# Value-projection bias moved out of the attention loop and merged with the output-projection bias into one precomputed row

A Trainium2 kernel in raw Bass, reviewed for correctness before it was run.

## The reference

~~~python
import numpy as np
import jax
import jax.numpy as jnp
def _softmax(x, axis=-1):
    return jax.nn.softmax(x, axis=axis)
def _gelu(x):
    return jax.nn.gelu(x, approximate=True)
def _silu(x):
    return jax.nn.silu(x)
def _sigmoid(x):
    return jax.nn.sigmoid(x)
def _layernorm(x, axis=-1, eps=1e-05):
    m = jnp.mean(x, axis=axis, keepdims=True)
    v = jnp.var(x, axis=axis, keepdims=True)
    return (x - m) / jnp.sqrt(v + eps)
def _scatter_add(tgt, idx, src, axis=0):
    return tgt.at[idx].add(src)
def _segment_sum(src, seg, n):
    return jax.ops.segment_sum(src, seg, n)
kernel_name = 'mk_seq_postln_d1_jaxref_r8_b9e803'
def setup_inputs(seed: int=0):
    np.random.seed(seed)
    _w = jnp.asarray
    def _L0_attn_setup():
        import math
        import jax, jax.numpy as jnp
        import numpy as np
        NUM_HEADS = 16
        HEAD_SIZE = 64
        HIDDEN = 128
        ROPE_BASE = 10000.0
        def _rope_cos_sin(seq_len, dim, dtype):
            inv_freq = 1.0 / ROPE_BASE ** (jnp.arange(0, dim, 2, dtype=jnp.float32) / dim)
            t = jnp.arange(seq_len, dtype=jnp.float32)
            freqs = jnp.einsum('s,d->sd', t, inv_freq)
            emb = jnp.concatenate([freqs, freqs], axis=-1)
            return (jnp.cos(emb).astype(dtype), jnp.sin(emb).astype(dtype))
        def _rotate_half(x):
            half = x.shape[-1] // 2
            return jnp.concatenate([-x[..., half:], x[..., :half]], axis=-1)
        def _apply_rope(q, k):
            cos, sin = _rope_cos_sin(q.shape[-2], q.shape[-1], q.dtype)
            q = q * cos + _rotate_half(q) * sin
            k = k * cos + _rotate_half(k) * sin
            return (q, k)
        key = jax.random.key(seed)
        ks = jax.random.split(key, 9)
        B, S = (2, 512)
        dt = jnp.bfloat16
        lim_in = 1.0 / math.sqrt(HIDDEN)
        inp = {'input_embeds': jax.random.normal(ks[0], (B, S, HIDDEN), dtype=dt), 'Wq': jax.random.uniform(ks[1], (NUM_HEADS * HEAD_SIZE, HIDDEN), dtype=dt, minval=-lim_in, maxval=lim_in), 'bq': jnp.zeros((NUM_HEADS * HEAD_SIZE,), dtype=dt), 'Wk': jax.random.uniform(ks[2], (NUM_HEADS * HEAD_SIZE, HIDDEN), dtype=dt, minval=-lim_in, maxval=lim_in), 'bk': jnp.zeros((NUM_HEADS * HEAD_SIZE,), dtype=dt), 'Wv': jax.random.uniform(ks[3], (NUM_HEADS * HEAD_SIZE, HIDDEN), dtype=dt, minval=-lim_in, maxval=lim_in), 'bv': jnp.zeros((NUM_HEADS * HEAD_SIZE,), dtype=dt), 'Wo': jax.random.uniform(ks[4], (HIDDEN, NUM_HEADS * HEAD_SIZE), dtype=dt, minval=-lim_in, maxval=lim_in), 'bo': jnp.zeros((HIDDEN,), dtype=dt)}
        return inp
    _L0_attn_in = _L0_attn_setup()
    def _L0_ffn_setup():
        import jax, jax.numpy as jnp
        import numpy as np
        N_EXPERTS = 8
        TOP_K = 2
        D_MODEL = 128
        HIDDEN = 512
        ROUTED_H = 128
        BATCH, SEQ = (2, 512)
        key = jax.random.key(seed)
        ks = jax.random.split(key, 8)
        std = 0.02
        return {'x': jax.random.normal(ks[0], (BATCH, SEQ, D_MODEL), dtype=jnp.float32), 'w12': std * jax.random.normal(ks[1], (N_EXPERTS, 2 * ROUTED_H, D_MODEL), dtype=jnp.float32), 'w3': std * jax.random.normal(ks[2], (N_EXPERTS, D_MODEL, ROUTED_H), dtype=jnp.float32), 'shared_w1': std * jax.random.normal(ks[3], (HIDDEN, D_MODEL), dtype=jnp.float32), 'shared_w2': std * jax.random.normal(ks[4], (HIDDEN, D_MODEL), dtype=jnp.float32), 'shared_w3': std * jax.random.normal(ks[5], (D_MODEL, HIDDEN), dtype=jnp.float32), 'router_w': std * jax.random.normal(ks[6], (N_EXPERTS, D_MODEL), dtype=jnp.float32), 'expert_bias': jnp.zeros((N_EXPERTS,), dtype=jnp.float32)}
    _L0_ffn_in = _L0_ffn_setup()
    _d = {'L0_attn_input_embeds': _L0_attn_in['input_embeds'], 'L0_attn_Wq': _L0_attn_in['Wq'], 'L0_attn_bq': _L0_attn_in['bq'], 'L0_attn_Wk': _L0_attn_in['Wk'], 'L0_attn_bk': _L0_attn_in['bk'], 'L0_attn_Wv': _L0_attn_in['Wv'], 'L0_attn_bv': _L0_attn_in['bv'], 'L0_attn_Wo': _L0_attn_in['Wo'], 'L0_attn_bo': _L0_attn_in['bo'], 'L0_ffn_w12': _L0_ffn_in['w12'], 'L0_ffn_w3': _L0_ffn_in['w3'], 'L0_ffn_shared_w1': _L0_ffn_in['shared_w1'], 'L0_ffn_shared_w2': _L0_ffn_in['shared_w2'], 'L0_ffn_shared_w3': _L0_ffn_in['shared_w3'], 'L0_ffn_router_w': _L0_ffn_in['router_w'], 'L0_ffn_expert_bias': _L0_ffn_in['expert_bias']}
    _x0 = _d['L0_attn_input_embeds']
    _d['L0_attn_input_embeds'] = jax.random.normal(jax.random.fold_in(jax.random.key(seed), 1), (4, 1024, 128), dtype=_x0.dtype)
    del _x0
    return _d
def reference(L0_attn_input_embeds, L0_attn_Wq, L0_attn_bq, L0_attn_Wk, L0_attn_bk, L0_attn_Wv, L0_attn_bv, L0_attn_Wo, L0_attn_bo, L0_ffn_w12, L0_ffn_w3, L0_ffn_shared_w1, L0_ffn_shared_w2, L0_ffn_shared_w3, L0_ffn_router_w, L0_ffn_expert_bias):
    def _L0_attn_ref(input_embeds, Wq, bq, Wk, bk, Wv, bv, Wo, bo):
        import math
        import jax, jax.numpy as jnp
        import numpy as np
        NUM_HEADS = 16
        HEAD_SIZE = 64
        HIDDEN = 128
        ROPE_BASE = 10000.0
        def _rope_cos_sin(seq_len, dim, dtype):
            inv_freq = 1.0 / ROPE_BASE ** (jnp.arange(0, dim, 2, dtype=jnp.float32) / dim)
            t = jnp.arange(seq_len, dtype=jnp.float32)
            freqs = jnp.einsum('s,d->sd', t, inv_freq)
            emb = jnp.concatenate([freqs, freqs], axis=-1)
            return (jnp.cos(emb).astype(dtype), jnp.sin(emb).astype(dtype))
        def _rotate_half(x):
            half = x.shape[-1] // 2
            return jnp.concatenate([-x[..., half:], x[..., :half]], axis=-1)
        def _apply_rope(q, k):
            cos, sin = _rope_cos_sin(q.shape[-2], q.shape[-1], q.dtype)
            q = q * cos + _rotate_half(q) * sin
            k = k * cos + _rotate_half(k) * sin
            return (q, k)
        B, S, _ = input_embeds.shape
        q = input_embeds @ Wq.T + bq
        k = input_embeds @ Wk.T + bk
        v = input_embeds @ Wv.T + bv
        def split_heads(x):
            return x.reshape(B, S, NUM_HEADS, HEAD_SIZE).transpose(0, 2, 1, 3)
        q, k, v = (split_heads(q), split_heads(k), split_heads(v))
        q, k = _apply_rope(q, k)
        scale = 1.0 / math.sqrt(HEAD_SIZE)
        scores = jnp.einsum('bhqd,bhkd->bhqk', q, k) * scale
        attn = jax.nn.softmax(scores, axis=-1)
        out = jnp.einsum('bhqk,bhkd->bhqd', attn, v)
        out = out.transpose(0, 2, 1, 3).reshape(B, S, NUM_HEADS * HEAD_SIZE)
        return out @ Wo.T + bo
    def _L0_ffn_ref(x, w12, w3, shared_w1, shared_w2, shared_w3, router_w, expert_bias):
        import jax, jax.numpy as jnp
        import numpy as np
        N_EXPERTS = 8
        TOP_K = 2
        D_MODEL = 128
        HIDDEN = 512
        ROUTED_H = 128
        BATCH, SEQ = (2, 512)
        b, s, d = x.shape
        xf = x.reshape(-1, d)
        shared = jax.nn.silu(xf @ shared_w1.T) * (xf @ shared_w2.T) @ shared_w3.T
        scores = jax.nn.sigmoid(xf @ router_w.T)
        _, top_idx = jax.lax.top_k(scores + expert_bias, TOP_K)
        mask = jax.nn.one_hot(top_idx, N_EXPERTS, dtype=xf.dtype).sum(axis=-2)
        gates = scores * mask
        h12 = jnp.einsum('td,ehd->teh', xf, w12)
        h1, h2 = jnp.split(h12, 2, axis=-1)
        h = jax.nn.silu(h1) * h2 * gates[:, :, None]
        routed = jnp.einsum('teh,edh->td', h, w3)
        return (shared + routed).reshape(b, s, d)
    x = L0_attn_input_embeds
    x = _layernorm(x + _L0_attn_ref(x, L0_attn_Wq, L0_attn_bq, L0_attn_Wk, L0_attn_bk, L0_attn_Wv, L0_attn_bv, L0_attn_Wo, L0_attn_bo), axis=-1)
    x = _layernorm(x + _L0_ffn_ref(x, L0_ffn_w12, L0_ffn_w3, L0_ffn_shared_w1, L0_ffn_shared_w2, L0_ffn_shared_w3, L0_ffn_router_w, L0_ffn_expert_bias), axis=-1)
    return x
_drawn_inputs = setup_inputs
def setup_inputs(seed=0):
    import zlib
    import numpy as np
    out = dict(_drawn_inputs(seed))
    spreads = {'L0_attn_bq': (0.0, 0.8),
     'L0_attn_bk': (0.0, 0.8),
     'L0_attn_bv': (0.0, 0.1),
     'L0_attn_bo': (0.0, 0.1),
     'L0_ffn_expert_bias': (0.0, 0.8)}
    factors = {'L0_attn_Wq': 3.03,
     'L0_attn_Wk': 2.989,
     'L0_ffn_w12': 8.0,
     'L0_ffn_w3': 8.0,
     'L0_ffn_shared_w1': 4.851,
     'L0_ffn_shared_w2': 4.829,
     'L0_ffn_shared_w3': 4.841,
     'L0_ffn_router_w': 8.0}
    for name, (base, spread) in spreads.items():
        noise = np.random.default_rng([zlib.crc32(name.encode()), seed]).standard_normal(out[name].shape)
        drawn = base * np.exp(spread * noise) if base else spread * noise
        out[name] = jnp.asarray(drawn.astype(out[name].dtype))
    for name, factor in factors.items():
        out[name] = (out[name] * factor).astype(out[name].dtype)
    return out
~~~

## The kernel before

This version passed the check below.

Parts that the change does not touch are left out, as marked.

~~~python
from contextlib import ExitStack
import numpy as np
import concourse.bass as bass
from concourse import mybir
F32 = mybir.dt.float32
F32R = mybir.dt.float32r
BF16 = mybir.dt.bfloat16
ALU = mybir.AluOpType
ACT = mybir.ActivationFunctionType
AX = mybir.AxisListType
P = 128
NB, S, D = 4, 1024, 128
NH, DH = 16, 64
PAIRS = NH // 2
NT = NB * S // P
KT = S // P
NE, FH = 8, 128
NSH = 4
NBLK = NE + NSH
GT = 4
NG = NT // GT
EPS = 1e-5
LOWEST = 3e38
SCALE = DH ** -0.5
BODIES = NB * PAIRS // 2
LEAD = 12
PBUF = 8
HALF = 512
PRO_EVACS = 6
CHAIN = NE + 3
BODY_EVACS = 16
EVAC_AT = 0
PV_AT = {4: (0,), 5: (1, 2), 7: (3, 4, 5)}
PV_LATE = {1: (6, 7)}
ODD = ({0: ('q', 0), 2: ('q', 1), 4: ('k', 0), 5: ('k', 1), 10: ('m', 0)}, {2: ('v', 0), 4: ('v', 1), 10: ('m', 0)})
V_SLOT = 1
SC = 0
ORDER = ((0, 2, 1), (1, 0, 2))
def odd_products(t, last):
    kept = {kind: True for kind in "qkvm"}
    if last:
        kept["q"] = kept["k"] = False
        if t >= V_SLOT + 2 - 0 or t == 2:
            kept["v"] = False
        if t == 3:
            kept["v"] = kept["m"] = False
    return {s: x for s, x in ODD[t % 2].items() if kept[x[0]]}
def is_static(x):
    return isinstance(x, int)
def build(nc, a, out):
    ctx = ExitStack()
    with ctx:
        def sb(name, shape, dt):
            return ctx.enter_context(nc.sbuf_tensor(name, shape, dt))
        def sem(name):
            return ctx.enter_context(nc.semaphore(name))
        ARENA = NT * NH * DH
        arena = sb("arena", [P, ARENA + NH * DH], BF16)
        attn_t = arena[:, 0:ARENA].rearrange("p (t c) -> p t c", t=NT)
        arena_f = arena[:, 0:ARENA].bitcast(F32)
        hid = arena_f[:, 0:2 * NBLK * 512].rearrange("p (g c t) -> p g c t", g=2, c=NBLK)
        sum2 = arena_f[:, 2 * NBLK * 512:2 * NBLK * 512 + 2 * GT * D].rearrange("p (g t d) -> p g t d", g=2, t=GT)
        raw_rw = sb("raw_rw", [P, NE], F32)
        xT = sb("xT", [P, NB * S], BF16)
        x1 = xT[:].rearrange("p (t d) -> p t d", t=NT)
        xtok = sb("xtok", [P, NT, D], BF16)
        wqkv = sb("wqkv", [P, 3, NH * DH], BF16)
        wq, wk, wv = (wqkv[:, k, :] for k in range(3))
        bq = sb("bq", [P, PAIRS], BF16)
        bk = sb("bk", [P, PAIRS], BF16)
        bqf = sb("bqf", [P, PAIRS], F32)
        bkf = sb("bkf", [P, PAIRS], F32)
        bv = sb("bv", [1, NH * DH], BF16)
        bo = sb("bo", [1, D], BF16)
        wo = sb("wo", [P, PAIRS, D], BF16)
        w3 = wqkv[:].rearrange("p a n -> p (a n)").bitcast(F32).rearrange("p (b d) -> p b d", b=NBLK)
        w_hi = sb("w_hi", [P, 2 * NBLK, FH], F32R)
        w_lo = sb("w_lo", [P, 2 * NBLK, FH], F32R)
        rw = sb("rw", [P, 3, NE], BF16)
        rw_rest = sb("rw_rest", [P, 2, NE], F32)
        ebias = sb("ebias", [P, NE], F32)
        order = sb("order", [P, NE], F32)
        cos = sb("cos", [P, S], BF16)
        sin = sb("sin", [P, S], BF16)
        ident = sb("ident", [P, P], BF16)
        ones = sb("ones", [1, P], BF16)
        eps = sb("eps", [P, GT], F32)
        power = sb("power", [P, GT], F32)
        qk_aug = sb("qk_aug", [P, 2, 2, 2, S], BF16)
        q_aug, k_aug = qk_aug[:, :, :, 0, :], qk_aug[:, :, :, 1, :]
        qk_raw = sb("qk_raw", [P, 2, S], BF16)
        qk_swap = sb("qk_swap", [P, 2, S], BF16)
        qk_cos = sb("qk_cos", [P, 2, S], BF16)
        qk_rope = sb("qk_rope", [P, 2, S], BF16)
        vt = sb("vt", [P, 2, KT, 2, DH + 1], BF16)
        prob = sb("prob", [P, PBUF, HALF], BF16)
        nmax = sb("nmax", [P, 2, KT], F32)
        nmax_hl = sb("nmax_hl", [P, 2, 2 * KT], BF16)
        nmax_t = sb("nmax_t", [2 * KT, P], BF16)
        o_sum = sb("o_sum", [P, 2, KT, DH + 1], F32)
        recip = sb("recip", [P, 2, KT], F32)
        aug_f = qk_aug[:].rearrange("p a b k s -> p (a b k s)").bitcast(F32)
        raw_w = sb("raw_w", [P, 2 * NBLK, FH], F32)
        sum1 = sb("sum1", [P, GT, D], F32)
        attn_tr = qk_raw
        stat = sb("stat", [P, GT, 6], F32)
# ... lines 107 to 121 left out
        pS = ctx.enter_context(nc.psum_tensor("pS", [P, 2, 512], F32))
        pY = ctx.enter_context(nc.psum_tensor("pY", [P, 2, 512], F32))
        ring = ctx.enter_context(nc.psum_tensor("ring", [P, 2, 1024], F32))
        pY_all = pY[:].rearrange("p a n -> p (a n)")
        odd = pY[:, 1, :]
        o_view = pY[:, 0, 0:4 * (DH + 1)].rearrange("p (q c) -> p q c", q=4)
        projected = [pY[:, 0, 0:D], pY[:, 1, 0:D], pS[:, 1, 0:D], pY[:, 1, 0:D]]
        logits = pY[:, 0, D:D + NT * NE]
        odd_m = pY[0:2 * KT, 1, 0:P // 2].bitcast(BF16)
        ld_q = sem("ld_q")
        ld_qk = sem("ld_qk")
# ... lines 133 to 135 left out
        ld_b = sem("ld_b")
        ld_w3 = sem("ld_w3")
        ld_id = sem("ld_id")
        aug_zero = sem("aug_zero")
        memz = [sem("zeros_even"), sem("zeros_odd")]
        consts = sem("consts")
        bias_f = sem("bias_f")
        score_full = sem("score_full")
        max_done = sem("max_done")
        misc_full = sem("misc_full")
        misc_done = sem("misc_done")
        st_full = sem("st_full")
        exp_done = sem("exp_done")
        pv_done = sem("pv_done")
        rec_done = sem("rec_done")
        out_copied = sem("out_copied")
        scaled = sem("scaled")
        hi_done = sem("hi_done")
        hl_done = sem("hl_done")
        mrow_in = sem("mrow_in")
        swap_in = sem("swap_in")
        aug_in = sem("aug_in")
        bias_done = sem("bias_done")
        cos_done = sem("cos_done")
        sin_done = sem("sin_done")
        rope_done = sem("rope_done")
        rope0 = sem("rope0")
        w_split = sem("w_split")
        r_split = sem("r_split")
        tr_full = sem("tr_full")
        tr_done = sem("tr_done")
        y_full = sem("y_full")
        sum1_done = sem("sum1_done")
        stat_done = sem("stat_done")
        mv_done = sem("mv_done")
        rstd_done = sem("rstd_done")
        var_done = sem("var_done")
        shift_done = sem("shift_done")
        x1_done = sem("x1_done")
        x1t_full = sem("x1t_full")
        x1t_r = sem("x1t_r")
        x1t_b = sem("x1t_b")
        logit_full = sem("logit_full")
        eneg_done = sem("eneg_done")
        rt = sem("rt")
        h_full = sem("h_full")
        silu_done = sem("silu_done")
        hid_done = sem("hid_done")
        yp_full = sem("yp_full")
        ac = sem("ac")
        out_ready = sem("out_ready")
        stored = [sem("stored_even"), sem("stored_odd")]
        block = ctx.enter_context(nc.Block())
        BLOCKS = [(0, 64), (32, 96)]
        MROW = [32, 0]
        ZROW = 34
        @block.sync
        def _(sp):
            sp.dma_start(wq, a["wqT"]).then_inc(ld_q, 16)
            sp.dma_start(xT[:, 0:S], a["xT"][:, 0:S]).then_inc(ld_q, 16)
            sp.dma_start(bq[:], a["bqT"]).then_inc(ld_qk, 16)
            sp.dma_start(bk[:], a["bkT"]).then_inc(ld_qk, 16)
            sp.dma_start(wk, a["wkT"]).then_inc(ld_qk, 16)
            sp.dma_start(cos[:], a["cos"]).then_inc(ld_rope, 16)
            sp.dma_start(sin[:], a["sin"]).then_inc(ld_rope, 16)
            sp.dma_start(wv, a["wvT"]).then_inc(ld_v, 16)
            sp.dma_start(bv[:], a["bv"]).then_inc(ld_v, 16)
            sp.dma_start(ident[:], a["ident"]).then_inc(ld_id, 16)
            def swap():
                for r in range(2):
                    sp.dma_start(qk_swap[64 * r:64 * r + 64, :, :],
                                 qk_raw[64 - 64 * r:128 - 64 * r, :, :]).then_inc(swap_in, 16)
            def spread(par, old=True):
                for h in range(2):
                    for b in BLOCKS[h]:
# ... lines 211 to 221 left out
            sp.wait_ge(rope0, 8)
            spread(0, old=False)
            sp.dma_start(xT[:, S:], a["xT"][:, S:]).then_inc(ld_qk, 16)
            sp.wait_ge(bias_done, 2)
            swap()
            sp.wait_ge(misc_done, PRO_EVACS)
            maxima(0, 0)
            def load_later(t):
                part = slice(t * NBLK // 2, (t + 1) * NBLK // 2)
                sp.dma_start(raw_w[:, part, :], a["w_upT"][:, part, :]).then_inc(ld_w, 16)
                for to, name in ([(xtok, "xtok")], [(wo, "woT"), (bo, "bo")], [(raw_rw, "rwT"), (ebias, "ebias")],
                                 [(order, "order")])[t]:
                    sp.dma_start(to[:], a[name]).then_inc(ld_b, 16)
            def body(j, last=False):
                evacs = j * BODY_EVACS + PRO_EVACS
                for t in range(4):
# ... lines 238 to 249 left out
                    evacs = evacs + len(turns)
                    if t % 2 == 0 and not last:
                        sp.wait_ge(bias_done, n * 2 + 4)
                        swap()
                    if is_static(j) and j == 0:
                        load_later(t)
            body(0)
            with sp.Fori(1, BODIES - 1) as j:
                body(j)
            body(BODIES - 1, True)
            sp.wait_ge(misc_done, (BODIES - 1) * BODY_EVACS + PRO_EVACS + 5)
            sp.dma_start(w3, a["w_downT"]).then_inc(ld_w3, 16)
            for g in range(NG):
                sp.wait_ge(out_ready, g + 1)
                sp.dma_start(out[:, g * GT:(g + 1) * GT, :], sum2[:, g % 2, :, :]).then_inc(stored[g % 2], 16)
            for par in range(2):
                sp.wait_ge(stored[par], 16 * (NG // 2))
        @block.tensor
        def _(pe):
            def score_mm(r, par, h, q, half):
                mm = pe.matmul(ring[:, r, half * 512:half * 512 + 512], q_aug[:, par, h, q * P:q * P + P],
                               k_aug[:, par, h, half * 512:half * 512 + 512], start=True, stop=True)
                if half:
                    mm.then_inc(score_full, 1)
            def qk_mm(kind, half, n_b, n_p):
                w = wq if kind == "q" else wk
                pe.matmul(odd, w[:, bass.ts(n_p, P)], xT[:, bass.ds(n_b * S + half * 512, 512)],
                          start=True, stop=True).then_inc(misc_full, 1)
            def v_half(to, half, n_b, n_p):
                for k in range(4):
                    o = to[:, k * P:k * P + P]
                    pe.matmul(o, xT[:, bass.ds(n_b * S + half * 512 + k * P, P)], wv[:, bass.ts(n_p, P)],
                              start=True, stop=False, skip_group_check=True)
                    mm = pe.matmul(o, ones[:], bv[:, bass.ts(n_p, P)], start=False, stop=True,
                                   skip_group_check=True)
                return mm
            def v_mm(half, n_b, n_p):
                v_half(odd, half, n_b, n_p).then_inc(misc_full, 1)
            def max_tr(head_par):
                pe.transpose(odd_m, nmax_hl[:, head_par, :], ident[:]).then_inc(misc_full, 1)
            def pv_mm(par, h, qh, kt):
                for q in range(4):
                    mm = pe.matmul(o_view[:, q, :], prob[:, kt, q * P:q * P + P], vt[:, par, kt, h, :],
                                   start=(kt == 0 and q == 0), stop=(kt == KT - 1), skip_group_check=True)
                mm.then_inc(pv_done, 1)
            def qk_pro(kind, n_p, to):
                w = wq if kind == "q" else wk
                for half in range(2):
                    mm = pe.matmul(to[:, half * 512:half * 512 + 512], w[:, n_p * P:n_p * P + P],
                                   xT[:, half * 512:half * 512 + 512], start=True, stop=True)
                mm.then_inc(misc_full, 1)
            pe.wait_ge(ld_q, 32)
            qk_pro("q", 0, ring[:, 0, :])
            pe.wait_ge(ld_qk, 48)
            qk_pro("k", 0, ring[:, 1, :])
            pe.wait_ge(ld_v, 32)
            pe.wait_ge(consts, 1)
            for half in range(2):
                mm = v_half(pS[:, half, :], half, 0, 0)
            mm.then_inc(misc_full, 1)
            qk_pro("q", 1, pY_all)
            pe.wait_ge(misc_done, 1)
            qk_pro("k", 1, ring[:, 0, :])
            pe.wait_ge(misc_done, PRO_EVACS - 1)
            pe.wait_ge(aug_in, 64)
            for m in range(LEAD):
# ... lines 316 to 323 left out
            pe.wait_ge(ld_qk, 64)
            def body(j, last=False):
                evacs = j * BODY_EVACS + PRO_EVACS
                for t in range(4):
# ... lines 328 to 330 left out
                    for s in range(16):
# ... lines 332 to 338 left out
                        pe.matmul(pS[:, s % 2, :], k_aug[:, par, h, kt * P:kt * P + P],
                                  q_aug[:, par, h, qh * HALF:qh * HALF + HALF],
                                  start=True, stop=True).then_inc(st_full, 1)
                        def scores():
                            m = 8 * t + s // 2 + LEAD
# ... lines 344 to 368 left out
                                    max_tr((t + 1) % 2)
                                elif kind == "v":
                                    if t < 2:
                                        v_mm(half, j // 4, j % 4 * 2 + 1)
                                    else:
                                        v_mm(half, (j + 1) // 4, (j + 1) % 4 * 2)
                                else:
                                    qk_mm(kind, half, (j + 1) // 4, (j + 1) % 4 * 2 + t // 2)
                        for step in ORDER[s % 2]:
                            (scores, products, odd_product)[step]()
                if last:
                    for i, late in sorted(PV_LATE.items()):
                        pe.wait_ge(exp_done, g * 16 + 15 + i)
                        for k in late:
                            pv_mm(1, 1, 1, k)
            body(0)
            with pe.Fori(1, BODIES - 1) as j:
                body(j)
            body(BODIES - 1, True)
            pe.wait_ge(scaled, NH)
            pe.wait_ge(ld_b, 96)
            def b1_tr(T, r):
                for c in range(PAIRS):
                    mm = pe.matmul(ring[:, r, c * P:c * P + P], attn_t[:, T, c * P:c * P + P], ident[:],
                                   start=True, stop=True, skip_group_check=True)
                mm.then_inc(tr_full, 1)
            def b1_proj(u):
                o = projected[u]
                for c in range(PAIRS):
                    pe.matmul(o, attn_tr[:, u % 2, c * P:c * P + P], wo[:, c, :],
                              start=(c == 0), stop=False, skip_group_check=True)
                pe.matmul(o, ones[:], bo[:], start=False, stop=True, skip_group_check=True).then_inc(y_full, 1)
            pe.wait_ge(max_done, NB * NH * KT)
            pe.wait_ge(misc_done, (BODIES - 1) * BODY_EVACS + PRO_EVACS + 5)
            b1_tr(0, 0)
            def x1_tr():
                for u in range(GT):
                    mm = pe.matmul(pS[:, 0, u * P:u * P + P], x1[:, x1_at[0] * GT + u, :], ident[:],
                                   start=True, stop=True, skip_group_check=True)
                mm.then_inc(x1t_full, 1)
            x1_at = [0]
            def router(G):
                pe.wait_ge(x1t_b, G + 1)
                for u in range(GT):
                    for part in range(3):
                        mm = pe.matmul(pY[:, 0, bass.ds(D + (G * GT + u) * NE, NE)],
                                       x1Tb[:, u * P:u * P + P], rw[:, part, :],
                                       start=(part == 0), stop=(part == 2), skip_group_check=True)
                mm.then_inc(logit_full, 1)
            def b1_group(G, last=False):
                begin = is_static(G) and G == 0
                pe.wait_ge(scaled, NB * NH if last else ((G + 1) // 2 + 1) * NH)
                for u in range(GT):
                    T = G * GT + u
                    if not (last and u == GT - 1):
                        if not (begin and u == 0):
                            pe.wait_ge(tr_done, T)
                        b1_tr(T + 1, (u + 1) % 2)
                    if u == 2 and not begin:
                        pe.wait_ge(x1_done, G)
                        x1_at[0] = G - 1
                        x1_tr()
                    pe.wait_ge(tr_done, T + 1)
                    if u == 3:
                        pe.wait_ge(sum1_done, T - 1)
                        if not (is_static(G) and G < 2):
                            router(G - 2)
                    elif not begin:
                        pe.wait_ge(sum1_done, T - (1 if u == 1 else 3))
                    b1_proj(u)
            pe.wait_ge(r_split, 5)
            b1_group(0)
            b1_group(1)
            with pe.Fori(2, NG - 1) as G:
                b1_group(G)
            b1_group(NG - 1, True)
            pe.wait_ge(sum1_done, NT)
            router(NG - 2)
            pe.wait_ge(x1_done, NG)
            x1_at[0] = NG - 1
            x1_tr()
            router(NG - 1)
            pe.wait_ge(w_split, 2)
            pe.wait_ge(ld_w3, 16)
            pe.wait_ge(x1t_r, NG)
            pe.wait_ge(x1t_b, NG)
            pe.wait_ge(eneg_done, 1)
            pe.wait_ge(sum1_done, NT)
            Y = [pY[:, 0, :], pY[:, 1, :], ring[:, 1, 512:1024]]
            H = [(pS[:, 0, :], pS[:, 1, :]), (ring[:, 0, 0:512], ring[:, 0, 512:1024])]
            def ffn_up(G, c, first):
                i = G * NBLK + c
                for k in range(2):
                    if not (first and c < 2):
                        pe.wait_ge((silu_done, hid_done)[k], i - 1)
                    b = 2 * c + k
                    for part in range(2):
                        mm = pe.matmul(H[c % 2][k], (w_hi, w_lo)[part][:, b, :], x1T[:, bass.ts(G, 512)],
                                       start=(part == 0), stop=(part == 1))
                mm.then_inc(h_full, 1)
            def ffn_down(G, c, gp, first):
                u, part = c // 3, c % 3
                if not (first and u == 0):
                    pe.wait_ge(ac, (G * GT + u - 1) * CHAIN + (4, 8, 9)[part])
                for b in range(4):
                    blk = part * 4 + b
                    o = Y[part][:, b * D:b * D + D] if part < 2 else Y[2][:, 0:D]
                    mm = pe.matmul(o, hid[:, gp, blk, u * P:u * P + P], w3[:, blk, :],
                                   start=(part < 2 or b == 0), stop=(part < 2 or b == 3),
                                   skip_group_check=True)
                mm.then_inc(yp_full, 1)
            def ffn_group(G, gp, first=False, second=False):
                for c in range(NBLK):
                    ffn_up(G, c, first)
                    if not first:
                        if c == 0:
                            pe.wait_ge(hid_done, G * NBLK)
                        ffn_down(G - 1, c, 1 - gp, second)
            ffn_group(0, 0, True)
            ffn_group(1, 1, False, True)
            with pe.Fori(1, NG // 2) as i:
                ffn_group(i * 2, 0)
                ffn_group(i * 2 + 1, 1)
            pe.wait_ge(hid_done, NG * NBLK)
            for c in range(NBLK):
                ffn_down(NG - 1, c, 1, False)
        @block.vector
        def _(dve):
            def aug_ones(h):
                dve.memset(k_aug[MROW[h]:MROW[h] + 2, :, h, :], 1.0).then_inc(aug_zero, 1)
            dve.memset(qk_aug[:, 0].rearrange("p b k s -> p (b k s)").bitcast(F32), 0.0).then_inc(memz[0], 1)
            dve.memset(vt[:, :, :, :, DH:DH + 1], 1.0)
            dve.memset(ones[:], 1.0)
            dve.memset(eps[:], EPS)
            dve.memset(power[:], -0.5).then_inc(consts, 1)
# ... lines 504 to 525 left out
            def row_max(r, hp, q, count):
                dve.wait_ge(score_full, count)
                dve.tensor_reduce(nmax[:, hp, q:q + 1], ring[:, r, :], AX.X, ALU.max,
                                  negate=True).then_inc(max_done, 1)
            def split_max(hp, head):
                dve.wait_ge(max_done, head * 8 + 8)
                dve.tensor_copy(nmax_hl[:, hp, 0:KT], nmax[:, hp, :]).then_inc(hi_done, 1)
                dve.wait_ge(hi_done, head + 1)
                dve.tensor_tensor(nmax_hl[:, hp, KT:2 * KT], nmax[:, hp, :], nmax_hl[:, hp, 0:KT],
                                  ALU.subtract).then_inc(hl_done, 1)
            def copy_out(g, hp, half, first):
                dve.wait_ge(pv_done, g * 16 + half * 8 + 8)
# ... lines 538 to 540 left out
            def reciprocals(g, hp):
                dve.wait_ge(out_copied, g * 2 + 2)
                dve.reciprocal(recip[:, hp, :], o_sum[:, hp, :, DH]).then_inc(rec_done, 1)
            for m in range(LEAD):
                if m == KT:
                    split_max(0, 0)
                row_max(m % 2, m // 8, m % 8, m + 1)
            def body(j, last=False):
                for t in range(4):
                    g = j * 4 + t
                    begin = is_static(j) and j == 0 and t == 0
                    for u in range(KT):
                        m = 8 * t + u + LEAD
                        if not (last and m >= 32):
                            row_max(m % 2, (m // 8) % 2, m % 8, j * 32 + m + 1)
                        if u == 0 and not begin:
                            copy_out(g - 1, (t + 1) % 2, 1, False)
                        if u == 1 and not begin:
                            reciprocals(g - 1, (t + 1) % 2)
                        if u == 3 and not (last and t == 3):
                            split_max((t + 1) % 2, g + 1)
                        if u == 4:
                            copy_out(g, t % 2, 0, is_static(j) and g < 2)
                if last:
                    copy_out(g, 1, 1, False)
                    reciprocals(g, 1)
            body(0)
            with dve.Fori(1, BODIES - 1) as j:
                body(j)
            body(BODIES - 1, True)
            dve.wait_ge(ld_b, 96)
            dve.tensor_copy(rw[:, 0, :], raw_rw[:]).then_inc(r_split, 1)
            dve.wait_ge(r_split, 1)
            dve.tensor_tensor(rw_rest[:, 0, :], raw_rw[:], rw[:, 0, :], ALU.subtract).then_inc(r_split, 1)
            dve.wait_ge(r_split, 2)
            dve.tensor_copy(rw[:, 1, :], rw_rest[:, 0, :]).then_inc(r_split, 1)
            dve.wait_ge(r_split, 3)
            dve.tensor_tensor(rw_rest[:, 1, :], rw_rest[:, 0, :], rw[:, 1, :], ALU.subtract).then_inc(r_split, 1)
            dve.wait_ge(r_split, 4)
            dve.tensor_copy(rw[:, 2, :], rw_rest[:, 1, :]).then_inc(r_split, 1)
            def x1tb_evac(G):
                dve.wait_ge(x1t_r, G + 1)
                if not (is_static(G) and G == 0):
                    dve.wait_ge(logit_full, G)
                dve.tensor_copy(x1Tb[:, 0:512], pS[:, 0, :]).then_inc(x1t_b, 1)
            def moments(count):
                dve.wait_ge(stat_done, count * GT)
                dve.memset(spacer[:], 0.0)
                for u in range(GT):
                    ins = dve.bn_aggr(mv[:, u, :], stat[:, u, :])
                ins.then_inc(mv_done, 1)
            def shifts(count):
                dve.wait_ge(rstd_done, count)
                dve.scalar_tensor_tensor(shift[:], mv[:, :, 0], -1.0, rstd[:], ALU.mult,
                                         ALU.mult).then_inc(shift_done, 1)
                dve.wait_ge(shift_done, count)
            def b1_stat(G, u):
                dve.wait_ge(sum1_done, G * GT + u + 1)
                dve.bn_stats(stat[:, u, :], sum1[:, u, :]).then_inc(stat_done, 1)
            def b1_group(G):
                if not (is_static(G) and G == 0):
                    dve.wait_ge(x1_done, G)
                for u in range(GT):
                    dve.wait_ge(y_full, G * GT + u + 1)
                    dve.tensor_tensor(sum1[:, u, :], projected[u], xtok[:, G * GT + u, :],
                                      ALU.add).then_inc(sum1_done, 1)
                    if u:
                        b1_stat(G, u - 1)
                b1_stat(G, GT - 1)
                moments(G + 1)
                if not (is_static(G) and G == 0):
                    x1tb_evac(G - 1)
# ... lines 613 to 621 left out
            Y = [pY[:, 0, :], pY[:, 1, :], ring[:, 1, 512:1024]]
# ... lines 623 to 628 left out
            def down(G, c, gp, first):
                u, part = c // 3, c % 3
                T = G * GT + u
                n = T * CHAIN
                dve.wait_ge(yp_full, T * 3 + part + 1)
                if part < 2:
                    for b in range(4):
                        e = part * 4 + b
                        y, weight = Y[part][:, b * D:b * D + D], gate[:, T, e:e + 1]
                        if e > 1:
                            dve.wait_ge(ac, n + e - 1)
# ... lines 640 to 661 left out
            def finish(G, gp):
# ... lines 663 to 666 left out
                ins.then_inc(out_ready, 1)
            def group(G, gp, first=False, done=False):
                for c in range(NBLK):
                    up(G, c, gp)
# ... lines 671 to 706 left out
            group(1, 1)
            group(2, 0, done=True)
            group(3, 1, done=True)
            with dve.Fori(2, NG // 2) as i:
                group(i * 2, 0, done=True)
                group(i * 2 + 1, 1, done=True)
            finish(NG - 2, 0)
            for c in range(NBLK):
                down(NG - 1, c, 1, False)
            finish(NG - 1, 1)
        @block.scalar
        def _(act):
            def evac(kind, half, par):
                if kind == "m":
                    act.activation(nmax_t[:], odd_m, ACT.Copy).then_inc(misc_done, 1)
                elif kind == "v":
                    act.activation(vt[:, par, 4 * half:4 * half + 4, :, 0:DH],
                                   odd.rearrange("p (k h c) -> p k h c", k=4, h=2),
                                   ACT.Copy).then_inc(misc_done, 1)
# ... lines 726 to 733 left out
            act.wait_ge(consts, 1)
            act.activation(vt[:, 0, :, :, 0:DH], pS[:].rearrange("p a (k h c) -> p (a k) h c", k=4, h=2),
                           ACT.Copy).then_inc(misc_done, 1)
            act.wait_ge(misc_full, 4)
# ... lines 738 to 743 left out
            evac("m", 0, 0)
            def body(j, last=False):
                evacs = j * BODY_EVACS + PRO_EVACS
                for t in range(4):
# ... lines 748 to 770 left out
            with act.Fori(1, BODIES - 1) as j:
                body(j)
            body(BODIES - 1, True)
            act.wait_ge(cos_done, 2 * (NB * PAIRS - 1))
            act.wait_ge(swap_in, 32 * NB * PAIRS)
            def x1t_evac(G):
                act.wait_ge(x1t_full, G + 1)
                act.activation(x1T[:, bass.ts(G, 512)], pS[:, 0, :], ACT.Copy).then_inc(x1t_r, 1)
            def b1_group(G):
                for u in range(GT):
                    act.wait_ge(tr_full, G * GT + u + 1)
                    if not (is_static(G) and G == 0 and u < 2):
                        act.wait_ge(y_full, G * GT + u - 1)
                    act.activation(attn_tr[:, u % 2, :], ring[:, u % 2, :], ACT.Copy).then_inc(tr_done, 1)
                    if u == 3 and not (is_static(G) and G == 0):
# ... lines 786 to 794 left out
            H1 = [pS[:, 0, :], ring[:, 0, 0:512]]
            def group(G, first=False):
                for c in range(NBLK):
                    i = G * NBLK + c
# ... lines 799 to 801 left out
                    act.activation(silu[:, c % 2, :], H1[c % 2], ACT.Silu).then_inc(silu_done, 1)
            group(0, True)
            group(1)
            with act.Fori(1, NG // 2) as i:
# ... lines 806 to 808 left out
        def _(pool):
            def scale(g, hp):
                pool.wait_ge(rec_done, g + 1)
                at = g // NH * (KT * NH * DH) + g % NH * DH
                to = arena[:, bass.ds(at, KT * NH * DH)].rearrange("p (q c) -> p q c", q=KT)[:, :, 0:DH]
                pool.tensor_tensor(to, o_sum[:, hp, :, 0:DH], recip[:, hp, :].unsqueeze(2).to_broadcast([P, KT, DH]),
                                   ALU.mult).then_inc(scaled, 1)
            def rotate(n, first):
                col = n % PAIRS
                for k in range(2):
                    pool.tensor_tensor(qk_raw[:, k, :], qk_raw[:, k, :],
                                       (bq, bk)[k][:, bass.ds(col, 1)].to_broadcast([P, S]),
                                       ALU.add).then_inc(bias_done, 1)
                if not is_static(n):
# ... lines 823 to 841 left out
            pool.wait_ge(misc_done, PRO_EVACS - 1)
            rotate(1, True)
            def pair(n):
                pool.wait_ge(misc_done, (n - 2) * (BODY_EVACS // 2) + PRO_EVACS + 4)
                pool.wait_ge(rope_done, (n - 2) * 2 + 2)
                rotate(n, False)
                scale(n * 2 - 4, 0)
            pair(2)
            with pool.Fori(3, NB * PAIRS) as n:
                pair(n)
            for g in range(NB * NH - 5, NB * NH - 2):
                scale(g, g % 2)
            pool.wait_ge(ld_w, 64)
            pool.tensor_copy(w_hi[:], raw_w[:]).then_inc(w_split, 1)
            pool.wait_ge(w_split, 1)
            pool.tensor_tensor(w_lo[:], raw_w[:], w_hi[:].bitcast(F32), ALU.subtract).then_inc(w_split, 1)
            for g in range(NB * NH - 2, NB * NH):
                scale(g, g % 2)
            with pool.Fori(0, 2 * NG) as G:
                pool.wait_ge(mv_done, G + 1)
                pool.tensor_tensor(var[:], mv[:, :, 1], eps[:], ALU.add).then_inc(var_done, 1)
                pool.wait_ge(var_done, G + 1)
                pool.tensor_tensor(rstd[:], var[:], power[:], ALU.pow).then_inc(rstd_done, 1)
_IN = ["xT", "xtok", "wqT", "wkT", "wvT", "bqT", "bkT", "bv", "bo", "woT", "w_upT", "w_downT", "rwT",
       "ebias", "cos", "sin", "ident", "order"]
def kernel(L0_attn_input_embeds, L0_attn_Wq, L0_attn_bq, L0_attn_Wk, L0_attn_bk, L0_attn_Wv, L0_attn_bv,
           L0_attn_Wo, L0_attn_bo, L0_ffn_w12, L0_ffn_w3, L0_ffn_shared_w1, L0_ffn_shared_w2,
           L0_ffn_shared_w3, L0_ffn_router_w, L0_ffn_expert_bias):
    import concourse.bacc as bacc
    from concourse.bass_utils import run_bass_kernel_spmd
    x = np.asarray(L0_attn_input_embeds).reshape(NB * S, D)
    bf16 = x.dtype
    freq = (1.0 / 10000.0 ** (np.arange(0, DH, 2, dtype=np.float32) / np.float32(DH))).astype(np.float32)
    angle = freq[:, None] * np.arange(S, dtype=np.float32)[None, :]
    cos, sin = np.cos(angle), np.sin(angle)
    w12 = np.asarray(L0_ffn_w12).reshape(2 * NE, FH, D)
    sw = np.stack([np.asarray(L0_ffn_shared_w1).reshape(NSH, FH, D),
                   np.asarray(L0_ffn_shared_w2).reshape(NSH, FH, D)], axis=1).reshape(2 * NSH, FH, D)
    sw3 = np.asarray(L0_ffn_shared_w3).reshape(D, NSH, FH).transpose(1, 0, 2)
    col = np.arange(NH * DH).reshape(PAIRS, 2, 2, DH // 2).transpose(0, 2, 1, 3).reshape(-1)
    host = {
        "xT": x.T,
        "xtok": x.reshape(NT, P, D).transpose(1, 0, 2),
        "wqT": np.asarray(L0_attn_Wq)[col].T,
        "wkT": np.asarray(L0_attn_Wk)[col].T,
        "wvT": np.asarray(L0_attn_Wv).T,
        "bqT": np.asarray(L0_attn_bq)[col].reshape(PAIRS, P).T,
        "bkT": np.asarray(L0_attn_bk)[col].reshape(PAIRS, P).T,
        "bv": np.asarray(L0_attn_bv).reshape(1, NH * DH),
        "bo": np.asarray(L0_attn_bo).reshape(1, D),
        "woT": np.asarray(L0_attn_Wo).T.reshape(PAIRS, P, D).transpose(1, 0, 2),
        "w_upT": np.concatenate([w12, sw]).transpose(2, 0, 1),
        "w_downT": np.concatenate([np.asarray(L0_ffn_w3), sw3]).transpose(2, 0, 1),
        "rwT": np.asarray(L0_ffn_router_w).T,
        "ebias": np.broadcast_to(np.asarray(L0_ffn_expert_bias)[None, :], (P, NE)),
        "cos": np.concatenate([cos] * 4).astype(bf16),
        "sin": np.concatenate([-sin, -sin, sin, sin]).astype(bf16),
        "ident": np.eye(P, dtype=np.float32).astype(bf16),
        "order": np.broadcast_to(NE - np.arange(NE, dtype=np.float32)[None, :], (P, NE)),
    }
    nc = bacc.Bacc("TRN2", target_bir_lowering=False, num_devices=1)
    arrays, aps = {}, {}
    for name in _IN:
        arr = np.ascontiguousarray(host[name])
        arrays["in_" + name] = arr
        aps[name] = nc.dram_tensor("in_" + name, arr.shape, mybir.dt.from_np(arr.dtype), kind="ExternalInput").ap()
    out = nc.dram_tensor("out_dram", (NB * S, D), F32, kind="ExternalOutput").ap()
    build(nc, aps, out.rearrange("(t p) d -> p t d", p=P))
    r = run_bass_kernel_spmd(nc, [arrays], core_ids=[0])
    return r.results[0]["out_dram"].reshape(NB, S, D)
~~~

## The change

Softmax weights sum to one, so the value bias passes through attention unchanged and adds the constant row bv·Woᵀ + bo to every token. The change drops the rank-1 bias matmul that followed each V-projection matmul. It computes the constant row once on TensorE after attention, splits it into a bf16 high part and a bf16 remainder on VectorE, and adds both parts at the end of each output projection. The aim is fewer matmuls in the attention loop with no loss of accuracy in the bias.

~~~diff
--- before.py
+++ after.py
@@ -69,10 +69,11 @@
         bq = sb("bq", [P, PAIRS], BF16)
         bk = sb("bk", [P, PAIRS], BF16)
         bqf = sb("bqf", [P, PAIRS], F32)
         bkf = sb("bkf", [P, PAIRS], F32)
-        bv = sb("bv", [1, NH * DH], BF16)
+        bv = sb("bv", [P, PAIRS], BF16)
         bo = sb("bo", [1, D], BF16)
+        bias_row = sb("bias_row", [1, 2, D], BF16)
         wo = sb("wo", [P, PAIRS, D], BF16)
         w3 = wqkv[:].rearrange("p a n -> p (a n)").bitcast(F32).rearrange("p (b d) -> p b d", b=NBLK)
         w_hi = sb("w_hi", [P, 2 * NBLK, FH], F32R)
         w_lo = sb("w_lo", [P, 2 * NBLK, FH], F32R)
@@ -163,8 +164,10 @@
         w_split = sem("w_split")
         r_split = sem("r_split")
         tr_full = sem("tr_full")
         tr_done = sem("tr_done")
+        bias_full = sem("bias_full")
+        bias_split = sem("bias_split")
         y_full = sem("y_full")
         sum1_done = sem("sum1_done")
         stat_done = sem("stat_done")
         mv_done = sem("mv_done")
@@ -277,12 +280,10 @@
                           start=True, stop=True).then_inc(misc_full, 1)
             def v_half(to, half, n_b, n_p):
                 for k in range(4):
                     o = to[:, k * P:k * P + P]
-                    pe.matmul(o, xT[:, bass.ds(n_b * S + half * 512 + k * P, P)], wv[:, bass.ts(n_p, P)],
-                              start=True, stop=False, skip_group_check=True)
-                    mm = pe.matmul(o, ones[:], bv[:, bass.ts(n_p, P)], start=False, stop=True,
-                                   skip_group_check=True)
+                    mm = pe.matmul(o, xT[:, bass.ds(n_b * S + half * 512 + k * P, P)], wv[:, bass.ts(n_p, P)],
+                                   start=True, stop=True, skip_group_check=True)
                 return mm
             def v_mm(half, n_b, n_p):
                 v_half(odd, half, n_b, n_p).then_inc(misc_full, 1)
             def max_tr(head_par):
@@ -396,9 +397,12 @@
                 o = projected[u]
                 for c in range(PAIRS):
                     pe.matmul(o, attn_tr[:, u % 2, c * P:c * P + P], wo[:, c, :],
                               start=(c == 0), stop=False, skip_group_check=True)
-                pe.matmul(o, ones[:], bo[:], start=False, stop=True, skip_group_check=True).then_inc(y_full, 1)
+                for part in range(2):
+                    mm = pe.matmul(o, ones[:], bias_row[:, part, :], start=False, stop=(part == 1),
+                                   skip_group_check=True)
+                mm.then_inc(y_full, 1)
             pe.wait_ge(max_done, NB * NH * KT)
             pe.wait_ge(misc_done, (BODIES - 1) * BODY_EVACS + PRO_EVACS + 5)
             b1_tr(0, 0)
             def x1_tr():
@@ -436,8 +440,12 @@
                     elif not begin:
                         pe.wait_ge(sum1_done, T - (1 if u == 1 else 3))
                     b1_proj(u)
             pe.wait_ge(r_split, 5)
+            for c in range(PAIRS):
+                pe.matmul(pY[0:1, 0, 0:D], bv[:, c:c + 1], wo[:, c, :], start=(c == 0), stop=False)
+            pe.matmul(pY[0:1, 0, 0:D], ones[:, 0:1], bo[:], start=False, stop=True).then_inc(bias_full, 1)
+            pe.wait_ge(bias_split, 2)
             b1_group(0)
             b1_group(1)
             with pe.Fori(2, NG - 1) as G:
                 b1_group(G)
@@ -577,8 +585,13 @@
             dve.wait_ge(r_split, 3)
             dve.tensor_tensor(rw_rest[:, 1, :], rw_rest[:, 0, :], rw[:, 1, :], ALU.subtract).then_inc(r_split, 1)
             dve.wait_ge(r_split, 4)
             dve.tensor_copy(rw[:, 2, :], rw_rest[:, 1, :]).then_inc(r_split, 1)
+            dve.wait_ge(bias_full, 1)
+            dve.tensor_copy(bias_row[:, 0, :], pY[0:1, 0, 0:D]).then_inc(bias_split, 1)
+            dve.wait_ge(bias_split, 1)
+            dve.tensor_tensor(bias_row[:, 1, :], pY[0:1, 0, 0:D], bias_row[:, 0, :],
+                              ALU.subtract).then_inc(bias_split, 1)
             def x1tb_evac(G):
                 dve.wait_ge(x1t_r, G + 1)
                 if not (is_static(G) and G == 0):
                     dve.wait_ge(logit_full, G)
@@ -886,9 +899,9 @@
         "wkT": np.asarray(L0_attn_Wk)[col].T,
         "wvT": np.asarray(L0_attn_Wv).T,
         "bqT": np.asarray(L0_attn_bq)[col].reshape(PAIRS, P).T,
         "bkT": np.asarray(L0_attn_bk)[col].reshape(PAIRS, P).T,
-        "bv": np.asarray(L0_attn_bv).reshape(1, NH * DH),
+        "bv": np.asarray(L0_attn_bv).reshape(PAIRS, P).T,
         "bo": np.asarray(L0_attn_bo).reshape(1, D),
         "woT": np.asarray(L0_attn_Wo).T.reshape(PAIRS, P, D).transpose(1, 0, 2),
         "w_upT": np.concatenate([w12, sw]).transpose(2, 0, 1),
         "w_downT": np.concatenate([np.asarray(L0_ffn_w3), sw3]).transpose(2, 0, 1),
~~~

## The check

The check is the build for the chip, then a run in the instruction-level simulator with its race detector on. The run must end, and the outputs must be finite and agree with the reference within bounds. The ways it can end:

A. it passes
B. a data race: two accesses to the same memory (SBUF, PSUM or DRAM) that nothing orders, a PSUM bank conflict among them
C. a semaphore race: a wait that different increments can meet, or an increment or clear that is not ordered with a wait and can change what the wait sees
D. deadlock or hang: instructions wait on each other for ever, whether the build finds the cycle, the simulator stops, or the run times out
E. NaN or inf turns up in an output or on the way
F. wrong values: finite, but they differ from the reference by more than the check allows
G. a read of memory that was never written or still holds another tile's data, or an access out of bounds
H. the build refuses the kernel: no space, an operand or instruction that the hardware rules do not allow, or a check of the builder such as low-precision accumulation
I. the chip stops the program with an error

## The review, before the run

**Algebra and layout.** The kernel divides by the sum in the ones column of `vt` (`recip` from `o_sum[:, hp, :, DH]`). The same bf16 `prob` values feed numerator and denominator, so a constant added to V comes out as exactly that constant. Removing it before attention and adding bv·Woᵀ later is therefore an identity.

`reshape(PAIRS, P).T` puts bv[c·128+p] at [p, c]. `woT` puts Woᵀ row c·128+p at [p, c, :]. V columns were never permuted; `col` touches only Wq, Wk, bq and bk. The contraction over p and c pairs the right elements.

**Shapes.** `bv[:, c:c + 1]` is [128,1] and `wo[:, c, :]` is [128,128], giving [1,128] at `pY[0:1, 0, 0:D]`. `ones[:, 0:1]` is [1,1] and `bo` is [1,128], giving the same output. In `b1_proj`, `ones[:]` is [1,128] and `bias_row[:, part, :]` is [1,128], giving [128,128]. A bf16 start at an odd element is 2-byte aligned and legal.

**The place that deserves the least trust: PSUM bank `pY[:, 0]`.** This bank held the PV accumulators in `o_view`, and the bias group is now its first writer after attention.
- The last reader is the final `copy_out`. `reciprocals` then waits `out_copied` at g*2+2 on VectorE, and the five `r_split` increments follow. TensorE passes `pe.wait_ge(r_split, 5)` before the bias group, the same order that protected `b1_proj(0)` before.
- Of `pY`, ScalarE evacuates only bank 1 at this stage. The `misc_done` wait precedes this point in any case.
- VectorE reads the row after `bias_full` reaches 1, which is raised on the last matmul of the group.
- TensorE touches bank 0 again only after `pe.wait_ge(bias_split, 2)`, which covers both VectorE reads. No race or bank conflict remains.
- Nine matmuls form the group: start on c = 0 only, stop on the `bo` matmul, nothing in between. The group check sees one opened and closed group. The PV groups ended with stop at kt = 7.
- The start clears written bits in quadrant 0. `b1_proj(0)` starts afresh, and the logits in this bank are written only later.

**`bias_row`.** VectorE writes part 0 and waits `bias_split` 1. It then reads part 0 and writes part 1, raising `bias_split` to 2. TensorE reads only after 2, and nothing rewrites the row. The subtract has one PSUM and one SBUF input, which the PSUM rules allow.

**Semaphores.** `bias_full` gets one increment from TensorE and is waited at 1. `bias_split` gets two ordered increments from VectorE and is waited at 1 and 2. Neither lies in a loop. `y_full` still rises once per `b1_proj`, now on the second bias part. `misc_full` still rises once per `v_mm` and once for the V projection of the prologue.

**Deadlock.** VectorE waits for `bias_full`. TensorE's waits before it are `scaled` NH, `ld_b` 96, `max_done`, `misc_done` and `r_split` 5. All are met by work earlier in the other engines' programs. TensorE then waits for `bias_split`, which needs only `bias_full`.

**Loads.** `ld_v` 32 still covers wv and bv and is waited in the prologue. `ld_b` 96 is six transfers, including wo and bo. `consts` still orders `ones` and the ones column of `vt`. The `w3` load overlays `wqkv`, not `bv`.

**V projection.** Each of the four column blocks now has a single start-and-stop matmul. A later start clears bits but not data, so earlier blocks stand.

**Space.** `bv` shrinks from 2048 to 16 bytes per partition and `bias_row` adds 512. Two semaphores are added to about sixty.

**Numerics.** The high/low split keeps about 16 bits of the row. V and the attention output are rounded without the bias, so rounding shifts slightly and is no coarser. Near-tied router choices could flip, but the earlier version carried similar noise. This is the only residual risk for values.

Chances: A 94, B 1, C 0.5, D 0.5, E 0.5, F 2, G 0.5, H 1, I 0.

Forecast: A.

## The result

The version passed the check.

## Which parts matter

Each of these was run through the same check:

- the change without its part at lines 281 to 284 (from `pe.matmul(o, xT[:, bass.ds(n_b * S + half * 512 + k * P, P)], wv[:, ba`) of the kernel before: was refused by the build ("IndexError: For AP AP { tensor: Py(0x7fb69c922020), offset: Int(0), ap: BoxedI64Pairs([[8, 128], [1, 8]]), const_val: None, runtime_checks: RuntimeChecks(None), dep_tracking_offset: None }, index DynSlice(start=0, size=128, step=1), with start_max=0, for dimension 1 is out of range [0, 8). This range may be overly conservative - you can refine it with nc.s_assert_within/ge/le() /   line 924, in kernel: build(nc, aps, out.rearrange("(t p) d -> p t d", p=P)) /   line 270, in build: @block.tensor")
- the change without its part at lines 400 to 400 (from `pe.matmul(o, ones[:], bo[:], start=False, stop=True, skip_group_check=`) of the kernel before: gave wrong values ("output 0 (4, 1024, 128): relative error 2.617e-01 (under 2e-2 is asked for); farthest at (3, 970, 125): -2.0764553546905518 for 1.8339393138885498")
- the change without its part at lines 440 to 440 (from `b1_group(0)`) of the kernel before: read memory that it had not written, or went out of bounds ("RuntimeError: Attempt to read data for sbuf tensor bias_row (id: 17) accessed memory that's uninitialized")

## Why

**The algebra.** `copy_out` collects `o_sum` with its ones column, and `recip` is taken from that column. The same `prob` values feed numerator and denominator, so a constant on V leaves attention as that constant. Moving bv past attention and adding bv·Woᵀ + bo once per token is therefore an identity up to rounding. `reshape(PAIRS, P).T` places bv[c·128+p] at [p, c], which matches `woT`, and V columns are not permuted by `col`.

The runs bear on three parts:
- With the old `v_half` kept, the build refused the slice `bv[:, bass.ts(n_p, P)]`. The new `bv` has only 8 columns, so 128 of them are "out of range [0, 8)". The layout change and the removal of the in-loop matmul belong together.
- With the old `b1_proj` line kept, only `bo` was added. The relative error was 2.617e-01 against the 2e-2 asked for. The bv·Woᵀ term is therefore too large to lose, and passing with it confirms that the layout pairs up well enough for the check.
- Without the bias group and its wait, the simulator reported that `bias_row` was read uninitialized. The block before `b1_group(0)` raises `bias_full`, without which VectorE never writes the row, and its `bias_split` wait keeps the read behind the writes. The run took out both together, so it does not test the wait alone.

**PSUM bank `pY[:, 0]`.** The bias group reuses the bank that held the PV accumulators.
- Before it, VectorE runs the last `copy_out`, then `reciprocals` with its wait on `out_copied`, then the five `r_split` increments. TensorE's `pe.wait_ge(r_split, 5)` stands in front of the bias group, so the reads are over.
- After it, VectorE reads the bank twice, in the copy and in the subtract. `pe.wait_ge(bias_split, 2)` holds TensorE until both are done.
- `b1_proj(0)` writes the same columns and has no `sum1_done` wait in the first trip (`begin`), so for this bank that line is the guard.
- Waiting for 1 instead would leave the subtract's read of PSUM, and the write of part 1, unordered with `b1_proj(0)` (not run).

**`bias_row`.** Part 0 is written and raises `bias_split` to 1. VectorE waits for it with `dve.wait_ge(bias_split, 1)` before reading part 0. The subtract then raises it to 2. Both semaphores serve this one row alone, outside any loop.

**No cycle.** In code order VectorE raises `r_split` to 5 and then waits on `bias_full`. TensorE waits on `r_split` 5, raises `bias_full`, then waits on `bias_split` 2. Each wait is met by something earlier in the other program. Putting the `bias_full` wait ahead of the `r_split` chain would make VectorE wait for TensorE, which would itself be waiting for `r_split` 5 (not run).

**Counts elsewhere.** `y_full` still rises once per `b1_proj`, on the last of the two bias matmuls. `v_half` still returns its last matmul, so `misc_full` still rises once per `v_mm` call and once for the two `v_half` calls of the prologue.

**Not settled.** No run drops the low half of `bias_row`, so the need for the split is not shown. By the drawn spreads the row is typically about 0.2, and rounding it to bf16 once would cost at most about 1e-3 for an element under 0.5. No run weakens or removes one of the three new waits alone.

## On a chip

By the Trainium skill's PSUM page, a one-partition matmul also sets the written bits of its columns on the rest of that 32-partition quadrant. The code makes this harmless, since `b1_proj` begins each group with `start=(c == 0)` over all 128 partitions. Speed, and the order of the semaphores on real silicon, are left open, and nothing shown measures them.

## The review in hindsight

The forecast was right. The step that decided it was tracing bank `pY[:, 0]` on both sides of the new group. `r_split` 5 closes the old readers, and "TensorE touches bank 0 again only after `pe.wait_ge(bias_split, 2)`, which covers both VectorE reads."

The softmax identity and the [p, c] pairing of `bv` with `wo` were also worked out, and the wrong values in the run without the new `b1_proj` part show that this term carries weight.

One thin place is the numerics. The review gives the split "about 16 bits" but never sizes the row against the bound. From the spreads in `setup_inputs` and the range of `Wo`, bv·Woᵀ comes out near 0.16 per element, so even a single bf16 rounding would be small beside 2e-2. That estimate sizes the rounding of the row. It does not settle the near-tied router choices, which the review leaves as "the only residual risk for values"; the passing run does that for these inputs.

## What to carry to other kernels

When a bias is folded past a normalised sum, change its layout, remove the old use and add the new term together. Here, leaving out single parts gave a refused build, wrong values or an uninitialised read. When a one-off result borrows a PSUM bank, check for a wait that closes the bank's old readers and a second that covers every read of the new result before the next writer. The Trainium skill's PSUM page adds that a matmul with few output partitions sets the bits of its columns across the whole quadrant, so check that the next group there begins with a start, and that no other group is open in that bank and quadrant, since the start would clear its bits.
